# A change to a kernel

A Trainium2 kernel in raw Bass. Each change is traced through the code before it is run; then its result is given, and at the end why.

## The inputs

From the reference program:

~~~python
kernel_name = 'mk_hybrid_d2_jaxref_r8_12bae8'
~~~

The reference program's inputs, by name, type and shape:

~~~text
L0_attn_a_x: float32 [2, 512, 512]
L0_attn_a_w_q: float32 [512, 512]
L0_attn_a_w_k: float32 [512, 512]
L0_attn_a_w_v: float32 [512, 512]
L0_attn_a_w_o: float32 [512, 512]
L0_attn_b_W_in: float32 [2048, 512]
L0_attn_b_conv_w: float32 [1024, 4]
L0_attn_b_conv_b: float32 [1024]
L0_attn_b_W_x: float32 [64, 1024]
L0_attn_b_W_dt: float32 [1024, 32]
L0_attn_b_b_dt: float32 [1024]
L0_attn_b_A_log: float32 [1024, 16]
L0_attn_b_D: float32 [1024]
L0_attn_b_W_out: float32 [512, 1024]
L0_ffn_w_gate: float32 [1376, 512]
L0_ffn_b_gate: float32 [1376]
L0_ffn_w_up: float32 [1376, 512]
L0_ffn_b_up: float32 [1376]
L0_ffn_w_down: float32 [512, 1376]
L0_ffn_b_down: float32 [512]
L1_attn_a_wq: float32 [4096, 512]
L1_attn_a_wk: float32 [1024, 512]
L1_attn_a_wv: float32 [1024, 512]
L1_attn_a_wo: float32 [512, 4096]
L1_attn_b_w_gate: float32 [1376, 512]
L1_attn_b_w_up: float32 [1376, 512]
L1_attn_b_w_down: float32 [512, 1376]
L1_ffn_route_w: float32 [8, 512]
L1_ffn_A: float32 [8, 16, 512]
L1_ffn_Bw: float32 [8, 512, 16]
~~~

## The kernel

This version passes the check below. Parts that the changes do not touch are left out, as marked.

~~~python
from contextlib import ExitStack
import numpy as np
import concourse.bass as bass
from concourse import mybir
F32 = mybir.dt.float32
F32R = mybir.dt.float32r
I32 = mybir.dt.int32
BF16 = mybir.dt.bfloat16
ALU = mybir.AluOpType
ACT = mybir.ActivationFunctionType
AX = mybir.AxisListType
P = 128
B, L, H = 2, 512, 512
TT, HC = L // P, H // P
INTER = 1376
FK = -(-INTER // P)
D_IN, N_ST, R_DT, K_CONV = 1024, 16, 32, 4
DT = D_IN // P
A_HEADS, A_DK = 32, 16
G_KV, G_REP, G_HD = 8, 4, 128
GH = G_KV * G_REP
SYS, IMG = 35, 107
E, R_LORA = 8, 16
EW = E * R_LORA + E
ARENA = 19300
TOPK = INTER // 2
TK_W = [512, 512, INTER - 1024]
LN_EPS, RMS_EPS = 1e-5, 1e-6
RING, RING_IN = 8, 4
HL = L // 2
QS = 8
def unit_names():
    names = [("aq", m) for m in range(HC)] + [("ak", m) for m in range(HC)]
    names += [("av", c) for c in range(HC)] + [("ao", c) for c in range(HC)]
    names += [(w, k) for k in range(FK) for w in ("fg", "fu", "fd")]
    names += [(w, i) for i in range(DT) for w in ("mx", "mg", "mo")]
    names += [("gv", i) for i in range(2 * HC)] + [("gk", g) for g in range(G_KV)]
    names += [(w, h) for h in range(G_KV * G_REP) for w in ("gq", "go")]
    names += [(w, j, c) for j in range(len(TK_W)) for w in ("tg", "tu") for c in range(HC)]
    names += [("td", k) for k in range(FK)]
    return names
UNIT_AT = {n: i for i, n in enumerate(unit_names())}
def schedule():
    s = []
    def ffn(b):
        return [("ffn", b, k) for k in range(FK + 1)]
    def scan(b):
        return [("scan", b, half, i, q) for half in range(2) for i in range(DT) for q in range(N_ST // QS)]
    def back(b):
        return [("mback", b, i) for i in range(DT + 1)]
    def mix(a, c):
        out, done = [], 0
        for n, item in enumerate(a):
            out.append(item)
            want = (n + 1) * len(c) // len(a)
            out += c[done:want]
            done = want
        return out
# ... lines 59 to 69 left out
def item_units(item):
# ... lines 71 to 83 left out
    if kind == "gqa":
        out = [("gv", i) for i in range(2 * HC)] + [("gk", 0), ("gq", 0)]
        for h in range(G_KV * G_REP):
            if h + 1 < G_KV * G_REP:
                if (h + 1) % G_REP == 0:
                    out.append(("gk", (h + 1) // G_REP))
                out.append(("gq", h + 1))
            if h % G_REP == 0 and h:
                out += [("go", h - G_REP + r) for r in range(G_REP)]
        return out + [("go", G_KV * G_REP - G_REP + r) for r in range(G_REP)]
# ... lines 94 to 96 left out
def columns(widths):
    at, out = 0, {}
    for name, w in widths:
        out[name] = (at, at + w)
        at += w
    return out, at
CONST, CONST_W = columns([("ident", P), ("mask", P), ("key_scale", P), ("cos", L), ("sin", L), ("rev", E)])
SMALL, SMALL_W = columns([("b_gate", FK), ("b_up", FK), ("conv_w", DT * K_CONV), ("conv_b", DT), ("b_dt", DT), ("D", DT),
                          ("A_log", DT * N_ST), ("W_x", DT * 64), ("W_dt", D_IN), ("route_A", HC * (E * R_LORA + E)), ("Bw", H)])
SEMS = """const_in small_in bdown_in x_in x_out unit_in_0 unit_in_1 unit_in_2 unit_in_3
unit_hi unit_split unit_used consts_ready eps_set negA_exp dve_step act_step x_added
ln_stat ln_sqrt ln_rows ln_turned ln_hi ln_lo
a_proj a_hi a_lo a_stack_out_0 a_stack_out_1 a_stack_in_0 a_stack_in_1 a_v a_v_kept a_scores a_shift a_exp
a_turned a_pT_act a_pT_dve a_values a_normed o_turned o_hi o_lo a_out
f_gate f_up f_gated f_mul f_split f_acc
m_proj m_pad_zero m_pad m_conv m_silu m_ssm m_ssm_kept m_rms_in m_rms_sqrt m_rows m_turned m_rows_kept m_bc_out m_bc_in
# ... lines 113 to 118 left out
def added_by_row(items):
    per = dict(attn_out=TT, gqa=TT * G_KV, lora=TT, topk=TT)
    total, done = 0, {}
    for it in items:
        n = per.get(it[0], 0)
        if it[0] == "ffn" and it[2] == FK or it[0] == "mback" and it[2] == DT:
            n = TT
        total += n
        done[it[1]] = total if n else done.get(it[1], 0)
    return done
def hybrid_layers(nc, x_d, units_d, const_d, small_d, bdown_d, out_d):
# ... lines 130 to 137 left out
    with ExitStack() as ctx:
        def sb(name, shape, dt=F32):
            return ctx.enter_context(nc.sbuf_tensor(name, shape, dt))
        s = {n: ctx.enter_context(nc.semaphore(n)) for n in SEMS}
# ... lines 142 to 153 left out
        x = sb("x_sb", [P, B, TT, H])
        hT_hi = sb("hT_hi", [P, B, HC, L], F32R)
        hT_lo = sb("hT_lo", [P, B, HC, L], F32R)
        w_in = sb("w_in", [P, RING_IN, 512])
        w_hi = sb("w_hi", [P, RING, 512], F32R)
        w_lo = sb("w_lo", [P, RING, 512], F32R)
        stat = sb("stat", [P, TT, 6])
        mv = sb("mv", [P, TT, 2])
        sd = sb("sd", [P, TT])
        f_g = sb("f_g", [P, 512])
        f_s = sb("f_s", [P, 512])
        f_hi = sb("f_hi", [P, 2, 512], F32R)
        f_lo = sb("f_lo", [P, 2, 512], F32R)
        areas = {"rows": (nc.sbuf_base, TT * H)}
        areas["stages"] = (nc.sbuf_base + 4 * TT * H, ARENA)
        cuts = {}
        def cut(stage, words, parts=1, dt=F32):
            at = cuts.get(stage, 0)
            cuts[stage] = at + words
            base, size = areas["rows" if stage in ("n", "l") else "stages"]
            assert cuts[stage] <= size, (stage, cuts[stage])
            t = nc.alloc_sbuf_tensor_at(f"{stage}_{at}", [P, words * 4 // mybir.dt.size(dt)], dt, offset=base + 4 * at, align_bytes=4)
            return t[:, :] if parts == 1 else t[:, :].rearrange("p (a c) -> p a c", a=parts)
        xn = cut("n", TT * H, TT)
        a_hi, a_lo = cut("a", 1024, 2, F32R), cut("a", 1024, 2, F32R)
        a_v = cut("a", TT * H, TT)
        a_q, a_k = cut("a", 1024, 2, F32R), cut("a", 1024, 2, F32R)
        a_p, a_pT = cut("a", 1024, 2), cut("a", 1024, 2)
        a_o = cut("a", TT * H, TT)
        a_oT_hi, a_oT_lo = cut("a", HC * L, HC, F32R), cut("a", HC * L, HC, F32R)
        a_max, a_shift = cut("a", 8), cut("a", 8)
        a_sum, a_inv = cut("a", 16), cut("a", 8)
        m_xs = cut("m", DT * L, DT)
        cuts["m_front"] = cuts["m"]
        m_bc = cut("m", 2 * N_ST * HL, 2 * N_ST)
        m_e, m_l, m_v = cut("m", HL), cut("m", HL), cut("m", HL)
        m_dt, m_dtx = cut("m", 2 * HL, 2), cut("m", 2 * HL, 2)
        m_dA, m_u, m_hc = cut("m", 4 * HL, 4), cut("m", 4 * HL, 4), cut("m", 4 * HL, 4)
        m_h = cut("m", 4 * HL, 4)
        m_last = cut("m", DT * N_ST)
        m_pad = cut("m_front", 2 * 516, 2)
        m_acc = cut("m_front", 1024, 2)
        m_ssmT = cut("m", 512)
        m_ssm, m_sq = cut("m_front", TT * 64, TT), cut("m_front", TT * 64, TT)
        m_rms = cut("m_front", 3 * TT)
        g_v = cut("g", TT * 1024, TT)
        g_sw, g_t1, g_t2, g_qk = cut("g", 512), cut("g", 512), cut("g", 512), cut("g", 512)
        g_k0_hi, g_k0_lo = cut("g", P, 1, F32R), cut("g", P, 1, F32R)
        g_k_hi, g_k_lo = cut("g", 512, 1, F32R), cut("g", 512, 1, F32R)
        g_q_hi, g_q_lo = cut("g", 1024, 2, F32R), cut("g", 1024, 2, F32R)
        g_s0 = cut("g", P)
        g_pr = cut("g", 1024, 2)
        g_pT = cut("g", TT * L, TT)
        g_a_hi, g_a_lo = cut("g", G_REP * L, G_REP, F32R), cut("g", G_REP * L, G_REP, F32R)
        g_max, g_sh, g_sum, g_inv = cut("g", TT), cut("g", TT), cut("g", TT), cut("g", TT)
# ... lines 209 to 219 left out
        ps = ctx.enter_context(nc.psum_tensor("ps", [P, 8, 512], F32))
        def col(name, lo=0, hi=None):
            a, b = (CONST if name in CONST else SMALL)[name]
            t = const if name in CONST else small
            return t[:, a + lo:(a + hi if hi is not None else b)]
        def across(ap, n):
            return ap.unsqueeze(ap.ndim).broadcast_to(list(ap.shape) + [n])
        ident = col("ident")
        stack_d = nc.dram_tensor("stack_scratch", (B, 2, A_HEADS, 4, A_DK, L), F32, kind="Internal").ap()
        bc_d = nc.dram_tensor("bc_scratch", (B, 2 * N_ST, L), F32, kind="Internal").ap()
        def counting(eng, step=None):
            made, seen, uses = {}, {}, {}
            def did(ins, sem=None):
                sem = step if sem is None else sem
                ins.then_inc(sem, 1)
                made[sem.name] = made.get(sem.name, 0) + 1
                eng.wait_ge(sem, made[sem.name])
            def need(sem, k=1):
                seen[sem.name] = seen.get(sem.name, 0) + k
                eng.wait_ge(sem, seen[sem.name])
            def reuse(name, sem, depth=1, step=1):
                uses[name] = uses.get(name, 0) + 1
                if uses[name] > depth:
                    eng.wait_ge(sem, step * (uses[name] - depth))
            def f_reuse():
                uses["f"] = uses.get("f", 0) + 1
                if uses["f"] > 2:
                    eng.wait_ge(s["unit_used"], down_units[uses["f"] - 3] + 1)
            def skip_f():
                uses["f"] = uses.get("f", 0) + 1
            return dict(did=did, need=need, reuse=reuse, f_reuse=f_reuse, skip_f=skip_f)
        block = ctx.enter_context(nc.Block())
        @block.sync
        def _(sp):
# ... lines 254 to 260 left out
            def load_units(upto):
                while at["u"] < min(upto, len(order)):
                    u = at["u"]
                    if u >= RING_IN:
                        sp.wait_ge(s["unit_split"], u - RING_IN + 1)
                    sp.dma_start(w_in[:, u % RING_IN], units_d[UNIT_AT[order[u]]]).then_inc(unit_in[u % RING_IN], 16)
                    at["u"] += 1
            def load_bc(b, half):
                for r in range(0, 2 * N_ST, 4):
                    sp.dma_start(m_bc[:, r:r + 4], bc_d[b, r:r + 4, half * HL:(half + 1) * HL].partition_broadcast(P))\
                        .then_inc(s["m_bc_in"], 16)
            for n, it in enumerate(items):
                nxt = first_unit[n] + len(item_units(it))
                b = it[1]
                if it[0] == "attn_qkv":
                    load_units(first_unit[n] + 2 * HC)
                    for qk in range(2):
                        for m in range(HC):
                            for part, sem, src in ((0, s["a_hi"], a_hi), (1, s["a_lo"], a_lo)):
                                c["need"](sem)
                                for r in range(2):
                                    slot = 2 * part + r if qk == 0 else 2 * r + part
                                    for h in range(8):
                                        sp.dma_start(stack_d[b, qk, 8 * m + h, slot], src[h * A_DK:(h + 1) * A_DK, m % 2].bitcast(F32))\
                                            .then_inc(stack_out[m % 2], 16)
                    load_units(nxt)
# ... lines 287 to 312 left out
        def _(pool):
            c = counting(pool)
            at = {"u": 0}
            def split_units(upto):
                while at["u"] < min(upto, len(order)):
                    u = at["u"]
                    raw, r = w_in[:, u % RING_IN], u % RING
                    pool.wait_ge(unit_in[u % RING_IN], 16 * (u // RING_IN + 1))
                    if u >= RING:
                        pool.wait_ge(s["unit_used"], u - RING + 1)
                    c["did"](nc.gpsimd.tensor_scalar(w_hi[:, r], raw, 1.0, 1.0, ALU.mult, ALU.mult), s["unit_hi"])
                    c["did"](nc.gpsimd.tensor_tensor(w_lo[:, r], raw, w_hi[:, r].bitcast(F32), ALU.subtract), s["unit_split"])
                    at["u"] += 1
            for n, it in enumerate(items):
                if it[0] == "scan":
# ... lines 328 to 333 left out
                    for st in range(q * QS, (q + 1) * QS, 2):
                        c["reuse"]("m_u", s["m_h"], 2, 2)
                        slot = st // 2 % 2 * 2
                        c["did"](nc.gpsimd.tensor_tensor(m_u[:, slot:slot + 2], m_dtx[:, i % 2].unsqueeze(1).broadcast_to([P, 2, HL]),
# ... lines 338 to 341 left out
        def _(pe):
            c = counting(pe)
            need = c["need"]
            T = nc.tensor
            drains, drained = {}, {}
            at = {"u": 0, "owed": 0, "stacks": [0, 0]}
            def claim(bank, sem):
                if bank in drained:
                    pe.wait_ge(*drained[bank])
                drains[sem.name] = drains.get(sem.name, 0) + 1
                drained[bank] = (sem, drains[sem.name])
                return ps[:, bank]
            def mm(out, lhsT, rhs, start, stop, sem=None):
                ins = T.matmul(out, lhsT, rhs, start=start, stop=stop)
                if sem is not None:
                    ins.then_inc(sem, 1)
                elif at["owed"]:
                    ins.then_inc(s["unit_used"], at["owed"])
                    at["owed"] = 0
            def mm3(out, lhi, llo, rhi, rlo, start, stop, sem=None):
                mm(out, llo, rhi, start, False)
                mm(out, lhi, rlo, False, False)
                mm(out, lhi, rhi, False, stop, sem)
            def turn(out, in_, sem=None):
                ins = T.transpose(out, in_, ident)
                if sem is not None:
                    ins.then_inc(sem, 1)
            def unit(name, ahead=0):
                u = at["u"] + ahead
                assert order[u] == name, (order[u], name)
                pe.wait_ge(s["unit_split"], u + 1)
                return w_hi[:, u % RING], w_lo[:, u % RING]
            def release(k=1):
                at["u"] += k
                at["owed"] += k
            def project(bank_ap, name, b, sem):
                hi, lo = unit(name)
                for k in range(HC):
                    w = slice(k * P, (k + 1) * P)
                    mm3(bank_ap, hi[:, w], lo[:, w], hT_hi[:, b, k], hT_lo[:, b, k], k == 0, k == HC - 1,
                        sem if k == HC - 1 else None)
                release()
            def rows(bank_ap, names, src_hi, src_lo, t, width, sem):
                for k in range(HC):
                    hi, lo = unit(names[k], k)
                    w = slice(t * P, (t + 1) * P)
                    mm3(bank_ap[:, 0:width], src_hi[:, k, w], src_lo[:, k, w], hi[:, 0:width], lo[:, 0:width],
                        k == 0, k == HC - 1, sem if k == HC - 1 else None)
            def turn_tiles(src, turned, drain):
                for k in range(HC):
                    o = claim(k, drain)
                    for t in range(TT):
                        turn(o[:, t * P:(t + 1) * P], src[:, t, k * P:(k + 1) * P], turned if t == TT - 1 else None)
            def ln(b):
                need(s["ln_rows"], TT)
                turn_tiles(xn, s["ln_turned"], s["ln_lo"])
                need(s["ln_lo"], HC)
            def attn_qkv(b):
                for w in ("aq", "ak"):
                    for m in range(HC):
                        project(claim(4 + m % 2, s["a_lo"]), (w, m), b, s["a_proj"])
                for t in range(TT):
                    rows(claim(t, s["a_v_kept"]), [("av", k) for k in range(HC)], hT_hi[:, b], hT_lo[:, b], t, H, s["a_v"])
                release(HC)
                need(s["a_v_kept"], TT)
            def attn_heads(b):
                steps = A_HEADS * TT
                for n in range(steps + 3):
                    if n < steps:
                        j, h, t = n // 8, n // 4 % 2, n % 4
                        if n % 8 == 0:
                            at["stacks"][j % 2] += 32
                            pe.wait_ge(stack_in[j % 2], at["stacks"][j % 2])
                        k = slice(64 * h, 64 * h + 64)
                        mm(claim(n % 3, s["a_exp"]), a_q[k, j % 2, t * P:(t + 1) * P], a_k[k, j % 2, :], True, True, s["a_scores"])
                    if 2 <= n < steps + 2:
                        m = n - 2
                        need(s["a_exp"])
                        o = claim(3 + m % 2, s["a_pT_act"] if m % 2 else s["a_pT_dve"])
                        for kt in range(TT):
                            turn(o[:, kt * P:(kt + 1) * P], a_p[:, m % 2, kt * P:(kt + 1) * P], s["a_turned"] if kt == TT - 1 else None)
                    if n >= 3:
                        m = n - 3
                        j, h, t = m // 8, m // 4 % 2, m % 4
                        need(s["a_pT_act"] if m % 2 else s["a_pT_dve"])
                        if m % 8 == 0:
                            claim(6 + j % 2, s["a_normed"])
                        at_o, at_v = (t * 2 + h) * A_DK, (2 * j + h) * A_DK
                        for kt in range(TT):
                            mm(ps[:, 6 + j % 2, at_o:at_o + A_DK], a_pT[:, m % 2, kt * P:(kt + 1) * P],
                               a_v[:, kt, at_v:at_v + A_DK], kt == 0, kt == TT - 1, s["a_values"] if kt == TT - 1 else None)
            def attn_out(b):
                need(s["a_normed"], A_HEADS // 2)
                turn_tiles(a_o, s["o_turned"], s["o_lo"])
                need(s["o_lo"], HC)
                for t in range(TT):
                    rows(claim(4 + t % 2, s["x_added"]), [("ao", k) for k in range(HC)], a_oT_hi, a_oT_lo, t, H, s["a_out"])
                release(HC)
            def down(name, k, last, split, acc, kp=P):
                need(split)
                hi, lo = unit(name)
                for t in range(TT):
                    if k == 0:
                        claim(t, s["x_added"])
                    w = slice(t * P, (t + 1) * P)
                    mm3(ps[:, t], f_hi[0:kp, k % 2, w], f_lo[0:kp, k % 2, w], hi[0:kp], lo[0:kp], k == 0, k == last,
                        acc if k == last else None)
                release()
            def ffn(b, k):
                if k < FK:
                    project(claim(4, s["f_gated"]), ("fg", k), b, s["f_gate"])
                    project(claim(5, s["f_mul"]), ("fu", k), b, s["f_up"])
                if k:
                    down(("fd", k - 1), k - 1, FK - 1, s["f_split"], s["f_acc"])
            def mfront(b):
                for i in range(DT):
                    project(claim(4 + i % 2, s["m_pad"]), ("mx", i), b, s["m_proj"])
                need(s["m_silu"], DT)
                claim(6, s["m_ssm_kept"])
                for t in range(TT):
                    for i in range(DT):
                        mm(ps[:, 6, t * 64:(t + 1) * 64], m_xs[:, i, t * P:(t + 1) * P], col("W_x", i * 64, (i + 1) * 64),
                           i == 0, i == DT - 1, s["m_ssm"] if (t, i) == (TT - 1, DT - 1) else None)
                need(s["m_rows"])
                o = claim(7, s["m_rows_kept"])
                for t in range(TT):
                    turn(o[0:64, t * P:(t + 1) * P], m_ssm[:, t], s["m_turned"] if t == TT - 1 else None)
                need(s["m_rows_kept"])
            def scan(b, half, i, q):
                def time_step(i):
                    mm(claim(6, s["m_dt_clip"])[:, 0:HL], col("W_dt", i * P, (i + 1) * P)[0:R_DT],
                       m_ssmT[0:R_DT, half * HL:(half + 1) * HL], True, True, s["m_dt_pre"])
                if (i, q) == (0, 0):
                    time_step(0)
                if q == 0:
                    claim(7, s["m_y_kept"])
                for st in range(q * QS, (q + 1) * QS, 2):
                    need(s["m_hc"])
                    slot = st // 2 % 2 * 2
                    mm(ps[:, 7], ident, m_hc[:, slot:slot + 2].rearrange("p a t -> p (a t)"), st == 0, st == N_ST - 2, s["m_y"])
                if q == 0 and i + 1 < DT:
                    time_step(i + 1)
            def mback(b, i):
                if i < DT:
                    project(claim(4 + i % 2, s["f_gated"]), ("mg", i), b, s["f_gate"])
                    drains[s["f_mul"].name] += 1
                if i:
                    down(("mo", i - 1), i - 1, DT - 1, s["f_split"], s["f_acc"])
            def gqa(b):
# ... lines 491 to 497 left out
                def scores(h, t):
                    w = (t + 1) * P
                    o = claim(1 + t % 3, s["g_exp"])
                    q_hi, q_lo = g_q_hi[:, h % 2, t * P:w], g_q_lo[:, h % 2, t * P:w]
                    if t == 0:
                        mm3(o[:, 0:P], q_hi, q_lo, g_k0_hi, g_k0_lo, True, True, s["g_scores"])
                    else:
                        mm3(o[:, 0:w], q_hi, q_lo, g_k_hi[:, 0:w], g_k_lo[:, 0:w], True, False)
                        mm(o[:, t * P:w], ident_r[:, :], mask_r[:, :], False, True, s["g_scores"])
                def turns(h, t):
                    need(s["g_p"])
                    o = claim(4 + t % 2, s["g_pT_act"] if t % 2 else s["g_pT_dve"])
                    for kt in range(t + 1):
                        turn(o[:, kt * P:(kt + 1) * P], g_pr[:, t % 2, kt * P:(kt + 1) * P], s["g_turned"] if kt == t else None)
                def values(h):
                    need(s["g_pT_act"], 2)
                    need(s["g_pT_dve"], 2)
                    o = claim(6, s["g_lo"])
                    for kt in range(TT):
                        mm(o[:, kt * P:], g_v[:, kt, h // G_REP * P:(h // G_REP + 1) * P], g_pT[:, kt, kt * P:],
                           kt == 0, kt == TT - 1, s["g_values"] if kt == TT - 1 else None)
                def out_rows(g):
                    need(s["g_lo"], G_REP)
                    for t in range(TT):
                        o = claim(7 if t % 2 else 0, s["x_added"])
                        for r in range(G_REP):
                            hi, lo = unit(("go", g * G_REP + r), r)
                            w = slice(t * P, (t + 1) * P)
                            mm3(o, g_a_hi[:, r, w], g_a_lo[:, r, w], hi, lo, r == 0, r == G_REP - 1,
                                s["g_out"] if r == G_REP - 1 else None)
                    release(G_REP)
                for h in range(GH):
# ... lines 530 to 544 left out
                    turns(h, 2)
                    if h % G_REP == 0 and h:
                        out_rows(h // G_REP - 1)
                    turns(h, 3)
                values(GH - 1)
                out_rows(G_KV - 1)
            def lora(b):
                for t in range(TT):
                    o = claim(4 + t // 2, s["l_read"]) if t % 2 == 0 else ps[:, 4 + t // 2]
                    a, w = t % 2 * EW, slice(t * P, (t + 1) * P)
                    for k in range(HC):
                        mm3(o[:, a:a + EW], hT_hi[:, b, k, w], hT_lo[:, b, k, w], ra_hi[:, k * EW:(k + 1) * EW],
                            ra_lo[:, k * EW:(k + 1) * EW], k == 0, k == HC - 1, s["l_h"] if k == HC - 1 and t % 2 else None)
                need(s["l_wh"])
                o = claim(6, s["l_kept"])
                for t in range(TT):
                    turn(o[:, t * P:(t + 1) * P], l_wh[:, t], s["l_turned"] if t == TT - 1 else None)
                need(s["l_kept"])
                for t in range(TT):
                    mm(claim(t, s["x_added"]), l_whT[:, t * P:(t + 1) * P], col("Bw"), True, True, s["l_out"])
            def topk(b):
                for j, w in enumerate(TK_W):
# ... lines 567 to 571 left out
                for k in range(FK + 1):
                    if k < FK:
                        kp = min(P, INTER - k * P)
                        o = claim(4 + k % 2, s["k_lo"])
                        for t in range(TT):
                            turn(o[0:kp, t * P:(t + 1) * P], k_s[:, t, k * P:k * P + kp], s["k_turned"] if t == TT - 1 else None)
                    if k:
                        down(("td", k - 1), k - 1, FK - 1, s["k_lo"], s["k_acc"], min(P, INTER - (k - 1) * P))
            stages = dict(ln=ln, attn_qkv=attn_qkv, attn_heads=attn_heads, attn_out=attn_out, ffn=ffn, mfront=mfront,
                          scan=scan, mback=mback, gqa=gqa, lora=lora, topk=topk)
            pe.wait_ge(s["const_in"], 16)
            pe.wait_ge(s["small_in"], 16)
            pe.wait_ge(s["consts_ready"], 1)
            for it in items:
                stages[it[0]](*it[1:])
        @block.scalar
        def _(act):
            c = counting(act, s["act_step"])
            did, need, reuse = c["did"], c["need"], c["reuse"]
            A = nc.scalar.activation
            heads_done = {"a": 0, "g": 0}
            def ln(b):
                need(s["ln_stat"])
                did(A(sd[:, :], mv[:, :, 1], ACT.Sqrt, bias=eps[:, 0:1]), s["ln_sqrt"])
                for k in range(HC):
                    need(s["ln_turned"])
                    did(A(hT_hi[:, b, k], ps[:, k], ACT.Copy), s["ln_hi"])
            def attn_qkv(b):
                for m in range(2 * HC):
                    need(s["a_proj"])
                    reuse(f"a_hi{m % 2}", stack_out[m % 2], 1, 32 * 16)
                    did(A(a_hi[:, m % 2], ps[:, 4 + m % 2], ACT.Copy), s["a_hi"])
                for t in range(TT):
                    need(s["a_v"])
                    did(A(a_v[:, t], ps[:, t], ACT.Copy), s["a_v_kept"])
            def attn_heads(b):
                base = heads_done["a"]
                for n in range(A_HEADS * TT + 2):
                    if n < A_HEADS * TT:
                        need(s["a_shift"])
                        reuse("a_p", s["a_turned"], 2)
                        if n % 8 == 0:
                            reuse("a_sum", s["a_normed"], 2)
                        did(A(a_p[:, n % 2], ps[:, n % 3], ACT.Exp, bias=a_shift[:, n % 4:n % 4 + 1], scale=A_DK ** -0.5,
                              accum_out=a_sum[:, n % 16:n % 16 + 1]), s["a_exp"])
                    m = n - 2
                    if m >= 0 and m % 2:
                        act.wait_ge(s["a_turned"], base + m + 1)
                        if base + m >= 2:
                            act.wait_ge(s["a_values"], base + m - 1)
                        did(A(a_pT[:, 1], ps[:, 4], ACT.Copy), s["a_pT_act"])
                heads_done["a"] += A_HEADS * TT
            def attn_out(b):
                for k in range(HC):
                    need(s["o_turned"])
                    did(A(a_oT_hi[:, k], ps[:, k], ACT.Copy), s["o_hi"])
            def ffn(b, k):
                if k < FK:
                    need(s["f_gate"])
                    reuse("f_g", s["f_mul"])
                    did(A(f_g[:, :], ps[:, 4], ACT.Silu, bias=col("b_gate", k, k + 1)), s["f_gated"])
            def mfront(b):
                need(s["m_pad_zero"])
                for i in range(DT + 1):
                    if i < DT:
                        need(s["m_proj"])
                        reuse("m_pad", s["m_conv"], 2)
                        did(A(m_pad[:, i % 2, K_CONV - 1:K_CONV - 1 + L], ps[:, 4 + i % 2], ACT.Copy), s["m_pad"])
                    if i:
                        need(s["m_conv"])
                        did(A(m_xs[:, i - 1], m_acc[:, (i - 1) % 2], ACT.Silu), s["m_silu"])
                need(s["m_rms_in"])
                did(A(m_rms, m_rms, ACT.Sqrt, bias=eps[:, 1:2]), s["m_rms_sqrt"])
                need(s["m_turned"])
                did(A(m_ssmT[0:64, :], ps[0:64, 7], ACT.Copy), s["m_rows_kept"])
            def scan(b, half, i, q):
                def time_step(i):
                    need(s["m_dt_pre"])
                    reuse("m_e", s["m_dt_sub"])
                    bias = col("b_dt", i, i + 1)
                    did(A(m_e, ps[:, 6, 0:HL], ACT.Abs, bias=bias))
                    did(A(m_e, m_e, ACT.Exp, scale=-1.0), s["m_dt_exp"])
                    did(A(m_l, m_e, ACT.Ln, bias=1.0), s["m_dt_ln"])
                if (i, q) == (0, 0):
                    time_step(0)
                if q == 0:
                    need(s["m_dtx"])
                for st in range(q * QS, (q + 1) * QS):
                    reuse("m_dA", s["m_h"], 4)
                    did(A(m_dA[:, st % 4], m_dt[:, i % 2], ACT.Exp, scale=negA[:, i * N_ST + st:i * N_ST + st + 1]), s["m_dA"])
                if q == 0 and i + 1 < DT:
                    time_step(i + 1)
            def mback(b, i):
                if i < DT:
                    need(s["f_gate"])
                    reuse("f_g", s["f_mul"])
                    did(A(f_g[:, :], ps[:, 4 + i % 2], ACT.Silu), s["f_gated"])
            def gqa(b):
                for half in range(2):
                    for t in range(TT):
                        need(s["g_v"])
                        did(A(g_v[:, t, half * 512:(half + 1) * 512], ps[:, t], ACT.Copy), s["g_v_kept"])
                def swap(bank, sem):
                    need(sem)
                    reuse("g_sw", s["g_rot"])
                    did(A(g_sw[0:64, :], ps[64:128, bank], ACT.Copy), s["g_swap"])
                    did(A(g_sw[64:128, :], ps[0:64, bank], ACT.Copy), s["g_swap"])
                def exp(t):
                    w = (t + 1) * P
                    need(s["g_shift"])
                    reuse("g_pr", s["g_turned"], 2)
                    did(A(g_pr[:, t % 2, 0:w], g_s0 if t == 0 else ps[:, 1 + t % 3, 0:w], ACT.Exp, bias=g_sh[:, t:t + 1],
                          scale=G_HD ** -0.5, accum_out=g_sum[:, t:t + 1]), s["g_exp"])
                def keep_turned(t):
                    act.wait_ge(s["g_turned"], heads_done["g"] * TT + t + 1)
                    if heads_done["g"]:
                        act.wait_ge(s["g_values"], heads_done["g"])
                    did(A(g_pT[:, 0:t + 1, t * P:(t + 1) * P], ps[:, 4 + t % 2, 0:(t + 1) * P].rearrange("p (a c) -> p a c", c=P),
                          ACT.Copy), s["g_pT_act"])
                def keep_values(h):
                    need(s["g_values"])
                    if h % G_REP == 0:
                        reuse("g_a_hi", s["g_out"], 1, TT)
                    did(A(g_a_hi[:, h % G_REP], ps[:, 6], ACT.Copy), s["g_hi"])
                swap(0, s["g_k"])
                swap(7, s["g_q"])
# ... lines 698 to 712 left out
            def lora(b):
                need(s["l_turned"])
                did(A(l_whT, ps[:, 6], ACT.Copy), s["l_kept"])
            def topk(b):
                lo = 0
# ... lines 718 to 723 left out
                for k in range(FK):
                    kp = min(P, INTER - k * P)
                    need(s["k_turned"])
                    c["f_reuse"]()
                    did(A(f_hi[0:kp, k % 2], ps[0:kp, 4 + k % 2], ACT.Copy), s["k_hi"])
            stages = dict(ln=ln, attn_qkv=attn_qkv, attn_heads=attn_heads, attn_out=attn_out, ffn=ffn, mfront=mfront,
                          scan=scan, mback=mback, gqa=gqa, lora=lora, topk=topk)
            act.wait_ge(s["small_in"], 16)
            act.wait_ge(s["eps_set"], 2)
            did(A(negA[:, :], col("A_log"), ACT.Exp), s["negA_exp"])
            act.wait_ge(s["consts_ready"], 1)
            for it in items:
                if it[0] in ("ffn", "mback"):
# ... lines 737 to 740 left out
        def _(dve):
            c = counting(dve, s["dve_step"])
            did, need, reuse = c["did"], c["need"], c["reuse"]
            V = nc.vector
            done = {"a": 0, "g": 0, "bits": 0}
            def split(hi, lo, src, sem):
                did(V.tensor_copy(hi, src))
                did(V.tensor_tensor(lo, src, hi.bitcast(F32), ALU.subtract), sem)
            def add_rows(b, t, bank):
                did(V.tensor_tensor(x[:, b, t], x[:, b, t], ps[:, bank], ALU.add), s["x_added"])
            def ln(b):
                for t in range(TT):
                    did(V.bn_stats(stat[:, t], x[:, b, t]))
                    did(V.bn_aggr(mv[:, t], stat[:, t]), s["ln_stat"] if t == TT - 1 else None)
                need(s["ln_sqrt"])
                did(V.reciprocal(sd[:, :], sd[:, :]))
                for t in range(TT):
                    did(V.tensor_scalar(xn[:, t], x[:, b, t], mv[:, t, 0:1], sd[:, t:t + 1], ALU.subtract, ALU.mult), s["ln_rows"])
                for k in range(HC):
                    need(s["ln_hi"])
                    did(V.tensor_tensor(hT_lo[:, b, k], ps[:, k], hT_hi[:, b, k].bitcast(F32), ALU.subtract), s["ln_lo"])
            def attn_qkv(b):
                for m in range(2 * HC):
                    need(s["a_hi"])
                    reuse(f"a_lo{m % 2}", stack_out[m % 2], 1, 32 * 16)
                    did(V.tensor_tensor(a_lo[:, m % 2], ps[:, 4 + m % 2], a_hi[:, m % 2].bitcast(F32), ALU.subtract), s["a_lo"])
            def attn_heads(b):
                base = done["a"]
                steps = A_HEADS * TT
                for n in range(steps + 4):
                    if n < steps:
                        r = slice(n % 4, n % 4 + 1)
                        need(s["a_scores"])
                        if n >= 4:
                            dve.wait_ge(s["a_exp"], base + n - 3)
                        did(V.reduce_max(a_max[:, r], ps[:, n % 3], AX.X))
                        did(V.tensor_scalar(a_shift[:, r], a_max[:, r], -A_DK ** -0.5, None, ALU.mult), s["a_shift"])
                    m = n - 2
                    if 0 <= m < steps and m % 2 == 0:
                        dve.wait_ge(s["a_turned"], base + m + 1)
                        if base + m >= 2:
                            dve.wait_ge(s["a_values"], base + m - 1)
                        did(V.tensor_copy(a_pT[:, 0], ps[:, 3]), s["a_pT_dve"])
                    m = n - 4
                    if m >= 0 and m % 8 == 7:
                        j = m // 8
                        dve.wait_ge(s["a_values"], base + m + 1)
                        did(V.reciprocal(a_inv, a_sum[:, j % 2 * 8:j % 2 * 8 + 8]))
                        inv = across(a_inv.rearrange("p (h t) -> p t h", h=2), A_DK)
                        did(V.tensor_tensor(a_o[:, :, 32 * j:32 * j + 32].rearrange("p t (h d) -> p t h d", h=2),
                                            ps[:, 6 + j % 2, 0:128].rearrange("p (t h d) -> p t h d", t=TT, h=2), inv, ALU.mult),
                            s["a_normed"])
                done["a"] += steps
            def attn_out(b):
                for k in range(HC):
                    need(s["o_hi"])
                    did(V.tensor_tensor(a_oT_lo[:, k], ps[:, k], a_oT_hi[:, k].bitcast(F32), ALU.subtract), s["o_lo"])
                for t in range(TT):
                    need(s["a_out"])
                    add_rows(b, t, 4 + t % 2)
            def add_accumulators(b, acc):
                for t in range(TT):
                    need(acc)
                    add_rows(b, t, t)
            def ffn(b, k):
                if k == 0:
                    for t in range(TT):
                        did(V.tensor_tensor(x[:, b, t], x[:, b, t], bdown[:, :], ALU.add))
                if k < FK:
                    need(s["f_gated"])
                    need(s["f_up"])
                    did(V.scalar_tensor_tensor(f_s[:, :], ps[:, 5], col("b_up", k, k + 1), f_g[:, :], ALU.add, ALU.mult), s["f_mul"])
                    c["f_reuse"]()
                    split(f_hi[:, k % 2], f_lo[:, k % 2], f_s[:, :], s["f_split"])
                else:
                    add_accumulators(b, s["f_acc"])
            def mfront(b):
                did(V.memset(m_pad[:, :, 0:K_CONV - 1], 0.0), s["m_pad_zero"])
                for i in range(DT):
                    need(s["m_pad"])
                    if i >= 2:
                        dve.wait_ge(s["m_silu"], b * DT + i - 1)
                    acc = m_acc[:, i % 2]
                    w = [col("conv_w", i * K_CONV + j, i * K_CONV + j + 1) for j in range(K_CONV)]
# ... lines 825 to 832 left out
                for k, (lo, hi) in enumerate(parts):
                    ms = m_rms[:, k * TT:(k + 1) * TT]
                    did(V.reduce_sum(ms, m_sq[:, :, lo:hi], AX.X))
                    did(V.tensor_scalar(ms, ms, 1.0 / (hi - lo), None, ALU.mult), s["m_rms_in"] if k == 2 else None)
                need(s["m_rms_sqrt"])
# ... lines 838 to 841 left out
            def scan(b, half, i, q):
                tokens = slice(half * HL, (half + 1) * HL)
                def time_step(i):
                    need(s["m_dt_exp"])
                    dt = m_dt[:, i % 2]
                    did(V.tensor_scalar(m_v, m_e, 1.0, 1.0, ALU.add, ALU.subtract))
                    did(V.tensor_scalar(dt, ps[:, 6, 0:HL], col("b_dt", i, i + 1), 0.0, ALU.add, ALU.max), s["m_dt_clip"])
                    did(V.tensor_tensor(m_v, m_v, m_e, ALU.subtract))
                    need(s["m_dt_ln"])
                    did(V.tensor_tensor(m_v, m_l, m_v, ALU.subtract), s["m_dt_sub"])
                    did(V.tensor_tensor(dt, dt, m_v, ALU.add))
                    did(V.tensor_tensor(m_dtx[:, i % 2], dt, m_xs[:, i, tokens], ALU.mult), s["m_dtx"])
                if (i, q) == (0, 0):
                    time_step(0)
                for st in range(q * QS, (q + 1) * QS, 2):
                    slot = st // 2 % 2 * 2
                    need(s["m_u"])
                    for r in range(2):
                        need(s["m_dA"])
                        at = i * N_ST + st + r
                        did(V.tensor_tensor_scan(m_h[:, slot + r], m_dA[:, slot + r], m_u[:, slot + r],
                                                 m_last[:, at:at + 1] if half else 0.0, ALU.mult, ALU.add), s["m_h"])
                    reuse("m_hc", s["m_y"], 2)
                    did(V.tensor_tensor(m_hc[:, slot:slot + 2], m_h[:, slot:slot + 2], m_bc[:, N_ST + st:N_ST + st + 2], ALU.mult), s["m_hc"])
                    if half == 0:
                        at = i * N_ST + st
                        did(V.tensor_copy(m_last[:, at:at + 2].unsqueeze(2), m_h[:, slot:slot + 2, HL - 1:HL]))
                if q == 0 and i + 1 < DT:
                    time_step(i + 1)
                need(s["m_y"], QS // 2)
# ... lines 872 to 875 left out
            def mback(b, i):
                if i < DT:
                    need(s["f_gated"])
                    did(V.tensor_tensor(f_s[:, :], m_xs[:, i], f_g[:, :], ALU.mult), s["f_mul"])
                    c["f_reuse"]()
                    split(f_hi[:, i % 2], f_lo[:, i % 2], f_s[:, :], s["f_split"])
                else:
                    add_accumulators(b, s["f_acc"])
            def gqa(b):
                def rope(bank):
                    need(s["g_swap"], 2)
                    did(V.tensor_tensor(g_t1, ps[:, bank], col("cos"), ALU.mult), s["g_cos"])
                    did(V.tensor_tensor(g_t2, g_sw, col("sin"), ALU.mult), s["g_rot"])
                    did(V.tensor_tensor(g_qk, g_t1, g_t2, ALU.add))
                def rope_k():
                    rope(0)
                    if done["g"]:
                        dve.wait_ge(s["g_scores"], done["g"] * TT)
                    split(g_k0_hi, g_k0_lo, g_qk[:, 0:P], None)
                    did(V.tensor_scalar(g_qk[:, 0:SYS], g_qk[:, 0:SYS], 0.5, None, ALU.mult))
                    did(V.tensor_scalar(g_qk[:, SYS:IMG], g_qk[:, SYS:IMG], 1.5, None, ALU.mult))
                    split(g_k_hi, g_k_lo, g_qk, s["g_k_split"])
                def rope_q(h):
                    rope(7)
                    split(g_q_hi[:, h % 2], g_q_lo[:, h % 2], g_qk, s["g_q_split"])
                def shift(t):
                    need(s["g_scores"])
                    src = ps[:, 1 + t % 3, 0:(t + 1) * P]
                    if t == 0:
                        did(V.tensor_tensor(g_s0, src, col("key_scale"), ALU.mult))
                        did(V.tensor_tensor(g_s0, g_s0, col("mask"), ALU.add))
                        src = g_s0
                    did(V.reduce_max(g_max[:, t:t + 1], src, AX.X))
                    did(V.tensor_scalar(g_sh[:, t:t + 1], g_max[:, t:t + 1], -G_HD ** -0.5, None, ALU.mult), s["g_shift"])
                def norm(t):
                    need(s["g_exp"])
                    p = g_pr[:, t % 2, 0:(t + 1) * P]
                    did(V.reciprocal(g_inv[:, t:t + 1], g_sum[:, t:t + 1]))
                    did(V.tensor_scalar(p, p, g_inv[:, t:t + 1], None, ALU.mult), s["g_p"])
                def keep_turned(t):
                    dve.wait_ge(s["g_turned"], done["g"] * TT + t + 1)
                    if done["g"]:
                        dve.wait_ge(s["g_values"], done["g"])
                    did(V.tensor_copy(g_pT[:, 0:t + 1, t * P:(t + 1) * P],
                                      ps[:, 4 + t % 2, 0:(t + 1) * P].rearrange("p (a c) -> p a c", c=P)), s["g_pT_dve"])
                def values_low(h):
                    need(s["g_hi"])
                    did(V.tensor_tensor(g_a_lo[:, h % G_REP], ps[:, 6], g_a_hi[:, h % G_REP].bitcast(F32), ALU.subtract), s["g_lo"])
                def add_group():
                    for t in range(TT):
                        need(s["g_out"])
                        add_rows(b, t, 7 if t % 2 else 0)
# ... lines 928 to 970 left out
            def topk(b):
# ... lines 972 to 982 left out
                with dve.Fori(0, 31) as bit:
                    def step(ins, k):
                        ins.then_inc(s["k_bits"], 1)
                        dve.wait_ge(s["k_bits"], bit * per + (base + k + 1))
                    step(V.tensor_scalar(k_cand, k_t, k_bit, None, ALU.bitwise_or), 0)
                    for t in range(TT):
# ... lines 989 to 1014 left out
            did(V.memset(eps[:, 1:2], RMS_EPS), s["eps_set"])
            dve.wait_ge(s["const_in"], 16)
            dve.wait_ge(s["small_in"], 16)
            dve.wait_ge(s["bdown_in"], 16)
            dve.wait_ge(s["x_in"], 32)
            did(V.tensor_copy(ident_r[:, :], ident))
            did(V.tensor_copy(mask_r[:, :], col("mask")))
            split(ra_hi[:, :], ra_lo[:, :], col("route_A"), None)
            dve.wait_ge(s["negA_exp"], 1)
            did(V.tensor_scalar(negA[:, :], negA[:, :], -1.0, None, ALU.mult), s["consts_ready"])
            for it in items:
                stages[it[0]](*it[1:])
def unit_block(name, w):
    def out_tile(m, rows):
        part = np.zeros((P, H), np.float32)
        part[:rows.shape[0]] = rows
        return part.T.reshape(HC, P, P).transpose(1, 0, 2).reshape(P, HC * P)
    def in_rows(cols):
        part = np.zeros((P, 512), np.float32)
        part[:cols.shape[1], :cols.shape[0]] = cols.T
        return part
# ... lines 1036 to 1055 left out
    def put(name, v):
        c[:, slice(*CONST[name])] = v
# ... lines 1058 to 1061 left out
    inv = np.float32(1.0) / np.float32(10000.0) ** (np.arange(0, G_HD, 2, dtype=np.float32) / np.float32(G_HD))
# ... lines 1063 to 1070 left out
    def put(name, v):
        a, b = SMALL[name]
        c[:v.shape[0], a:b] = v.reshape(v.shape[0], -1)
    def by_tile(v, n):
        pad = np.zeros((n * P,) + v.shape[1:], np.float32)
        pad[:v.shape[0]] = v
        return pad.reshape((n, P) + v.shape[1:]).swapaxes(0, 1)
# ... lines 1078 to 1090 left out
def kernel(**inputs):
# ... lines 1092 to 1102 left out
    args = [nc.dram_tensor(n, a.shape, mybir.dt.from_np(a.dtype), kind="ExternalInput").ap() for n, a in arrays.items()]
    out = nc.dram_tensor("out", (B, L, H), F32, kind="ExternalOutput").ap()
# ... lines 1105 to 1108 left out
~~~

## The check

Each version is built for the chip and then run in the instruction-level simulator with its race detector on. The run must end, and the outputs must be finite and agree with the reference within bounds. A version can fail by a data race, a semaphore race, a deadlock, NaN or inf, wrong values, a read of memory that it has not written, or a refusal by the build. The simulator fills memory that was never written with NaN and refuses most reads of bytes that still belong to an earlier tile. The race detector takes semaphore waits and drains, with what follows from them, as order. Queue order serves between TensorE's matmuls and transposes, except in the row-tile case below; on another engine it does not order a compute instruction's write after an earlier compute instruction's read, whatever the distance. It also counts as data races, when nothing orders them, two engines on one PSUM bank and 32-partition quadrant, reads included; two matmuls from different row tiles of one tiling mode into one bank and quadrant; and two Pool instructions in which different Q7 cores both read or both write the same 16 partitions, the cores being counted from each operand's start partition. A wait on an engine's compute instruction covers its earlier compute instructions. Most reads of SBUF or PSUM bytes last written under another tensor's name are refused, padding included.

## Change 1, to the kernel above

~~~diff
--- before.py
+++ after.py
@@ -22,6 +22,7 @@
 SYS, IMG = 35, 107
 E, R_LORA = 8, 16
 EW = E * R_LORA + E
+A_TURN, A_VALUES = 3, 5
 ARENA = 19300
 TOPK = INTER // 2
 TK_W = [512, 512, INTER - 1024]
@@ -178,7 +179,7 @@
         a_hi, a_lo = cut("a", 1024, 2, F32R), cut("a", 1024, 2, F32R)
         a_v = cut("a", TT * H, TT)
         a_q, a_k = cut("a", 1024, 2, F32R), cut("a", 1024, 2, F32R)
-        a_p, a_pT = cut("a", 1024, 2), cut("a", 1024, 2)
+        a_p, a_pT = cut("a", 2048, 4), cut("a", 3 * 512, 3)
         a_o = cut("a", TT * H, TT)
         a_oT_hi, a_oT_lo = cut("a", HC * L, HC, F32R), cut("a", HC * L, HC, F32R)
         a_max, a_shift = cut("a", 8), cut("a", 8)
@@ -406,29 +407,29 @@
                 need(s["a_v_kept"], TT)
             def attn_heads(b):
                 steps = A_HEADS * TT
-                for n in range(steps + 3):
+                for n in range(steps + A_VALUES):
                     if n < steps:
                         j, h, t = n // 8, n // 4 % 2, n % 4
                         if n % 8 == 0:
                             at["stacks"][j % 2] += 32
                             pe.wait_ge(stack_in[j % 2], at["stacks"][j % 2])
                         k = slice(64 * h, 64 * h + 64)
-                        mm(claim(n % 3, s["a_exp"]), a_q[k, j % 2, t * P:(t + 1) * P], a_k[k, j % 2, :], True, True, s["a_scores"])
-                    if 2 <= n < steps + 2:
-                        m = n - 2
+                        mm(claim(n % 4, s["a_exp"]), a_q[k, j % 2, t * P:(t + 1) * P], a_k[k, j % 2, :], True, True, s["a_scores"])
+                    m = n - A_TURN
+                    if 0 <= m < steps:
                         need(s["a_exp"])
-                        o = claim(3 + m % 2, s["a_pT_act"] if m % 2 else s["a_pT_dve"])
+                        o = claim(4 + m % 2, s["a_pT_act"] if m % 2 else s["a_pT_dve"])
                         for kt in range(TT):
-                            turn(o[:, kt * P:(kt + 1) * P], a_p[:, m % 2, kt * P:(kt + 1) * P], s["a_turned"] if kt == TT - 1 else None)
-                    if n >= 3:
-                        m = n - 3
+                            turn(o[:, kt * P:(kt + 1) * P], a_p[:, m % 4, kt * P:(kt + 1) * P], s["a_turned"] if kt == TT - 1 else None)
+                    m = n - A_VALUES
+                    if m >= 0:
                         j, h, t = m // 8, m // 4 % 2, m % 4
                         need(s["a_pT_act"] if m % 2 else s["a_pT_dve"])
                         if m % 8 == 0:
                             claim(6 + j % 2, s["a_normed"])
                         at_o, at_v = (t * 2 + h) * A_DK, (2 * j + h) * A_DK
                         for kt in range(TT):
-                            mm(ps[:, 6 + j % 2, at_o:at_o + A_DK], a_pT[:, m % 2, kt * P:(kt + 1) * P],
+                            mm(ps[:, 6 + j % 2, at_o:at_o + A_DK], a_pT[:, m % 3, kt * P:(kt + 1) * P],
                                a_v[:, kt, at_v:at_v + A_DK], kt == 0, kt == TT - 1, s["a_values"] if kt == TT - 1 else None)
             def attn_out(b):
                 need(s["a_normed"], A_HEADS // 2)
@@ -606,20 +607,20 @@
                     did(A(a_v[:, t], ps[:, t], ACT.Copy), s["a_v_kept"])
             def attn_heads(b):
                 base = heads_done["a"]
-                for n in range(A_HEADS * TT + 2):
+                for n in range(A_HEADS * TT + A_TURN + 1):
                     if n < A_HEADS * TT:
                         need(s["a_shift"])
-                        reuse("a_p", s["a_turned"], 2)
+                        reuse("a_p", s["a_turned"], 4)
                         if n % 8 == 0:
                             reuse("a_sum", s["a_normed"], 2)
-                        did(A(a_p[:, n % 2], ps[:, n % 3], ACT.Exp, bias=a_shift[:, n % 4:n % 4 + 1], scale=A_DK ** -0.5,
+                        did(A(a_p[:, n % 4], ps[:, n % 4], ACT.Exp, bias=a_shift[:, n % 4:n % 4 + 1], scale=A_DK ** -0.5,
                               accum_out=a_sum[:, n % 16:n % 16 + 1]), s["a_exp"])
-                    m = n - 2
+                    m = n - A_TURN - 1
                     if m >= 0 and m % 2:
                         act.wait_ge(s["a_turned"], base + m + 1)
-                        if base + m >= 2:
-                            act.wait_ge(s["a_values"], base + m - 1)
-                        did(A(a_pT[:, 1], ps[:, 4], ACT.Copy), s["a_pT_act"])
+                        if base + m >= 3:
+                            act.wait_ge(s["a_values"], base + m - 2)
+                        did(A(a_pT[:, m % 3], ps[:, 4 + m % 2], ACT.Copy), s["a_pT_act"])
                 heads_done["a"] += A_HEADS * TT
             def attn_out(b):
                 for k in range(HC):
@@ -767,28 +768,28 @@
             def attn_heads(b):
                 base = done["a"]
                 steps = A_HEADS * TT
-                for n in range(steps + 4):
+                for n in range(steps + A_VALUES + 1):
                     if n < steps:
                         r = slice(n % 4, n % 4 + 1)
                         need(s["a_scores"])
                         if n >= 4:
                             dve.wait_ge(s["a_exp"], base + n - 3)
-                        did(V.reduce_max(a_max[:, r], ps[:, n % 3], AX.X))
+                        did(V.reduce_max(a_max[:, r], ps[:, n % 4], AX.X))
                         did(V.tensor_scalar(a_shift[:, r], a_max[:, r], -A_DK ** -0.5, None, ALU.mult), s["a_shift"])
-                    m = n - 2
+                    m = n - A_TURN - 1
                     if 0 <= m < steps and m % 2 == 0:
                         dve.wait_ge(s["a_turned"], base + m + 1)
-                        if base + m >= 2:
-                            dve.wait_ge(s["a_values"], base + m - 1)
-                        did(V.tensor_copy(a_pT[:, 0], ps[:, 3]), s["a_pT_dve"])
-                    m = n - 4
+                        if base + m >= 3:
+                            dve.wait_ge(s["a_values"], base + m - 2)
+                        did(V.tensor_copy(a_pT[:, m % 3], ps[:, 4 + m % 2]), s["a_pT_dve"])
+                    m = n - A_VALUES - 1
                     if m >= 0 and m % 8 == 7:
                         j = m // 8
                         dve.wait_ge(s["a_values"], base + m + 1)
                         did(V.reciprocal(a_inv, a_sum[:, j % 2 * 8:j % 2 * 8 + 8]))
                         inv = across(a_inv.rearrange("p (h t) -> p t h", h=2), A_DK)
                         did(V.tensor_tensor(a_o[:, :, 32 * j:32 * j + 32].rearrange("p t (h d) -> p t h d", h=2),
-                                            ps[:, 6 + j % 2, 0:128].rearrange("p (t h d) -> p t h d", t=TT, h=2), inv, ALU.mult),
+                                            ps[:, 6 + j % 2, 0:P].rearrange("p (t h d) -> p t h d", t=TT, h=2), inv, ALU.mult),
                             s["a_normed"])
                 done["a"] += steps
             def attn_out(b):
~~~

### Trace

1. The hunks in order.
- `A_TURN, A_VALUES = 3, 5`: new lags.
- `a_p` grows to 4 slots (2048 words), `a_pT` to 3 slots (1536 words); all later "a" cuts move up by 1536 words.
- PE `attn_heads`: scores go to banks `n % 4`; transposes lag 3, use banks `4 + m % 2`, read `a_p[:, m % 4]`; values lag 5, read `a_pT[:, m % 3]`, banks 6/7 as before.
- ACT: 132 trips; `reuse("a_p", a_turned, 4)`; Exp from `ps[:, n % 4]` into `a_p[:, n % 4]`; odd-m copy lags 4, waits `a_values >= base+m-2`, writes `a_pT[:, m % 3]`.
- DVE: 134 trips; `reduce_max` on bank `n % 4`; even-m copy lags 4; normalisation lags 6; `0:128` becomes `0:P`, the same value.

2. Space. The "a" cuts: 2048 + 2048 + 2048 (`a_hi/lo`, `a_v`, `a_q/k`) + 3584 + 2048 + 4096 + 40 = 15912 words, under `ARENA = 19300`. The assert holds. Copies and Exp keep their engines, dtypes and [128, 512] shapes.

3. Score banks 0 to 3. `claim(n % 4, a_exp)` records the count base+n+1, so score n+4 waits for Exp n. Exp n follows `need(a_shift)`, which follows DVE's `reduce_max` on that bank, so both readers are finished. At n = 0..3 the claims wait on `a_v_kept` from `attn_qkv`. Scores with h = 0 and h = 1 come from different row tiles; bank n%4 is shared by n and n+4, which have different h, and the chain score n → `a_scores` → `a_shift` → `a_exp` → claim orders them. `attn_out`'s `claim(k, o_lo)` waits `a_exp` for the last four steps.

4. Transpose banks 4 and 5. `claim(4 + m % 2, ...)`: bank 4 goes with `a_pT_dve` (even m), bank 5 with `a_pT_act` (odd m). DVE reads `ps[:, 4 + m % 2]` for even m, bank 4; ACT reads bank 5 for odd m. Each bank has one reader, and turn m+2 waits for copy m. For m = 0, 1 the claims wait `a_lo` of the projections, whose DVE subtract follows `need(a_hi)`, covering ACT's read too.

5. `a_p`. Exp n, use number base+n+1, waits `a_turned >= base+n-3`, that is turn n-4, the last reader of slot n%4. With 128 steps a call, 128 % 4 = 0, so slots line up across batches. Turn m reads after `need(a_exp)`, count base+m+1. Both directions are ordered.

6. `a_pT`. Copy m waits `a_values >= base+m-2`, that is values m-3, the last reader of slot m%3. Values m-3 itself waited for copy m-3, so the alternation of writers ACT/DVE on one slot is ordered. Does 128 % 3 = 2 break the second call? With base = 128: m = 0 writes slot 0, last read by step 126, and waits only 126 (steps up to 125). But copy 0 also waits `a_turned >= 129`, a TensorE instruction issued after all values matmuls of the first call, and a wait on an engine's compute instruction covers its earlier compute instructions. The same holds for m = 1, 2. Values m: `need` on its parity's semaphore counts m//2+1 within the call, which is copy m.

7. Deadlock by program order, steady state. PE trip n: score n (needs Exp n-4), turn n-3 (needs Exp n-3, copy n-5), values n-5 (needs copy n-5). ACT trip n: Exp n (needs shift n, turn n-4), copy n-4 (needs turn n-4, values n-7). DVE trip n: max n (needs score n, Exp n-4), copy n-4, norm at n-6.
- Copy n-5 lies in ACT or DVE trip n-1, needing turn n-5 (PE trip n-2), values n-8 (PE trip n-3), and in front of it max or Exp n-1, needing score n-1 (PE trip n-1). All are earlier PE trips.
- Exp n-3 needs shift n-3 (DVE trip n-3) and turn n-7. Earlier again.
No cycle among these.

8. The normalisation waits. Norm j has m = 8j+7 at DVE trip 8j+13 and needs values 8j+7, PE trip 8j+12, which is reachable since PE trip 8j+12 needs only DVE trips up to 8j+11. ACT at n % 8 == 0: `reuse("a_sum", a_normed, 2)`; n = 8(j+2) waits for norm j. For j = 0: ACT trip 16 needs DVE trip 13, which needs score 13, Exp 9, turn 9 is not needed (m = 9 is odd), values 7. None depends on ACT trip 16. PE `claim(6 + j % 2, a_normed)` at m = 8(j+2), PE trip 8j+21, waits norm j at DVE trip 8j+13: long done.

9. `a_sum`. Norm j reads columns j%2*8..+8, written by Exp 8j..8j+7; the wait `a_values >= base+8j+8` follows turn 8j+7 on TensorE, which waited for Exp 8j+7. The overwrite by Exp 8j+16 waits norm j, and Exp 8j+17.. follow that wait in ACT's stream. Exp 8j+8..8j+15 write the other half. Bank `6 + j % 2` is read by norm j while values of j+1 write the other bank.

10. `a_shift`, `a_max`. Slot n%4 is rewritten after `a_exp >= base+n-3`, Exp n-4: unchanged and sufficient. For n < 4 in the second call, `need(a_scores)` follows PE's earlier waits on all `a_exp`.

11. Loop ends. PE: range(133), last turn n = 130 (m = 127), last values n = 132 (m = 127). ACT: range(132), n = 131 gives m = 127, the last odd copy; m never reaches 128. DVE: range(134), last even copy m = 126 at n = 130; last norm m = 127 at n = 133. Totals per call: 128 scores, Exps, turns, values; 64 copies each; 16 norms, matching `need(a_normed, A_HEADS // 2)`. First trips: m < 0 is skipped on all three engines; with base = 0, m = 0, 1, 2 write fresh slots with no `a_values` wait.

12. The stacks `a_q`, `a_k`. The lines that load them and increment `stack_in` (287 to 312) are left out. The printed side: scores are still issued at trip n and `a_scores` counts are unchanged, and PE still waits `stack_in` at n % 8 == 0.

13. Moved bytes. `a_pT`, `a_o`, `a_oT_*` and the statistics sit higher in the arena shared with "m" and "g". Every slot is written under its own name before reading: `a_p` by Exp, `a_pT` by whole-bank copies, `a_o` by the norms. `schedule` is partly left out, so which stage neighbours attention in the arena is not visible. In the printed lines the attention writes follow waits on TensorE instructions of the stage, behind `ln`'s `need(ln_rows)`, and its last reads precede `x_added`; the extent 15912 stays within what "m" and "g" already overlay.

14. Weighing. No fault is found in the printed lines: banks, slots and counts agree across the three engines, and each wait points to an earlier trip. The riskiest new access is the copy into `a_pT[:, m % 3]` by alternating engines, closed by `wait_ge(a_values, base + m - 2)` and, at the call boundary, by `wait_ge(a_turned, base + m + 1)`. The forecast is a pass.

Verdict before the run: it passes the check (chance of passing: 88 in 100).

### Result

The version passed the check.

## Why change 1 passed

A near version failed with a data race:

~~~text
PsumBankConflict: PSUM bank conflict (core 0): DVE READ(ps) and the earlier PE WRITE(ps) both use PSUM bank 7, partitions 0-31, and nothing orders them: the earlier instruction is PE instruction #254 and engine DVE is only synchronized with PE instructions through #246.
Prior Instruction I-5485 :  PE Matmult out=[dt.float32@ps_set+3712:[[4096, 128], [1, 16]]] in=[dt.float32@a_2048_52_set+1568:[[2048, 128], [1, 16]], dt.float32@a_8192_56_set+1408:[[1536, 128], [1, 128]]] start_tensor_calc=False stop_tensor_calc=True tile_size=(128, 128) tile_position=(0, 0)  update:S[a_values]++1
[cut]
~~~

From that version to this one (the hunks that bear on the fault; 3 others are left out):

~~~diff
--- before.py
+++ after.py
@@ -426,14 +426,10 @@
                         j, h, t = m // 8, m // 4 % 2, m % 4
                         need(s["a_pT_act"] if m % 2 else s["a_pT_dve"])
-                        if m == 0:
-                            claim(7, s["a_normed"])
-                        if m % 8 == 0 and j > 1:
-                            pe.wait_ge(s["a_normed"], b * A_HEADS // 2 + j - 1)
-                        at_o, at_v = j % 2 * P + (t * 2 + h) * A_DK, (2 * j + h) * A_DK
+                        if m % 8 == 0:
+                            claim(6 + j % 2, s["a_normed"])
+                        at_o, at_v = (t * 2 + h) * A_DK, (2 * j + h) * A_DK
                         for kt in range(TT):
-                            mm(ps[:, 7, at_o:at_o + A_DK], a_pT[:, m % 3, kt * P:(kt + 1) * P],
+                            mm(ps[:, 6 + j % 2, at_o:at_o + A_DK], a_pT[:, m % 3, kt * P:(kt + 1) * P],
                                a_v[:, kt, at_v:at_v + A_DK], kt == 0, kt == TT - 1, s["a_values"] if kt == TT - 1 else None)
-                drains["a_normed"] += A_HEADS // 2 - 1
-                drained[7] = (s["a_normed"], drains["a_normed"])
             def attn_out(b):
                 need(s["a_normed"], A_HEADS // 2)
@@ -794,5 +790,5 @@
                         inv = across(a_inv.rearrange("p (h t) -> p t h", h=2), A_DK)
                         did(V.tensor_tensor(a_o[:, :, 32 * j:32 * j + 32].rearrange("p t (h d) -> p t h d", h=2),
-                                            ps[:, 7, j % 2 * P:(j % 2 + 1) * P].rearrange("p (t h d) -> p t h d", t=TT, h=2), inv, ALU.mult),
+                                            ps[:, 6 + j % 2, 0:P].rearrange("p (t h d) -> p t h d", t=TT, h=2), inv, ALU.mult),
                             s["a_normed"])
                 done["a"] += steps
~~~

The exposed place is the values accumulator. TensorE starts head pair j+1 while VectorE still normalises pair j. The normalisation itself waits only for `a_values >= base + m + 1`, which does not cover the matmuls of the next pair.

The Trainium skill, "PSUM — Partial Sum Buffer", says that two engines on one bank and quadrant collide even at different columns, and the check applies the same rule. This version keeps `ps[:, 6 + j % 2, ...]` on both sides, so consecutive pairs use different banks. `claim(6 + j % 2, s["a_normed"])` makes pair j+2 wait for normalisation j.

The near version put both pairs in bank 7, split by `j % 2 * P`. Its message decodes to step m = 8:
- `+3712` is 7·512 + 128, the first of the odd pairs' columns (128 to 255) in bank 7.
- `+1408` is `a_pT` slot 2, kt 3, and 8 % 3 = 2.
- `+1568` is kt 3 with `at_v` = 32.

The VectorE read is cut from the message. It is likely normalisation j = 0, in trip 13. There `need(s["a_scores"])` covers score 13, likely #246, and four transposes and four matmuls later comes #254. The wait on `a_normed` under `j > 1` guards only the reuse of columns.

The trace in hindsight. No step that bears on the result is false. Step 14's "each wait points to an earlier trip" is too wide, since by step 7 Exp n waits for shift n and max n for score n, in trips of the same number; the order still has no cycle. Steps 8 and 9 decided it: "read by norm j while values of j+1 write the other bank", together with the claim at PE trip 8j+21. Step 14 named `a_pT` as the riskiest access, while the near version broke at the values bank.

Steps 12 and 13 rested on left-out lines, the stack loads and `schedule`. The pass settles both for the simulator: neither the stacks nor the moved arena cuts raised a race or a stale read. Behaviour on the chip is not run.

To carry over. When a change re-lags a pipeline or reassigns PSUM banks, take each VectorE or ScalarE read of PSUM and list the TensorE writes issued after the instruction it waits for. None may reach the same bank and quadrant unordered, even at disjoint columns.
